# A change to a kernel

A Trainium2 kernel in Tile for eight cores. Each change is traced through the code before it is run; then its result is given, and at the end why.

## The inputs

From the reference program:

~~~python
kernel_name = 'mk_conv_attn_hybrid_d2_conv_nchw512_r4_e19f9f'
~~~

The reference program's inputs, by name, type and shape, before any split over the cores:

~~~text
x: bfloat16 [16, 128, 16, 16]
L0_conv_Wq: bfloat16 [128, 128, 3, 3]
L0_conv_Wk: bfloat16 [128, 128, 3, 3]
L0_conv_Wv: bfloat16 [128, 128, 3, 3]
L0_conv_Wc: bfloat16 [128, 128, 3, 3]
L0_conv_gamma: bfloat16 [128]
L0_conv_beta: bfloat16 [128]
L1_attn_wq_s: bfloat16 [128, 128]
L1_attn_wk_s: bfloat16 [128, 128]
L1_attn_wv_r: bfloat16 [128, 32]
L1_attn_wq_r: bfloat16 [128, 128]
L1_attn_wk_ret: bfloat16 [16, 16]
L1_attn_w_out: bfloat16 [128, 128]
L1_ffn_Wg: bfloat16 [128, 8]
L1_ffn_W1: bfloat16 [8, 128, 512]
L1_ffn_W2: bfloat16 [8, 512, 128]
~~~

## The kernel

This version passes the check below.

~~~python
import numpy as np
import ml_dtypes
from contextlib import ExitStack
from concourse import mybir
import concourse.bass as bass
from concourse.libnrt import PhysicalAddress, get_dma_mask_from_physical, logical_to_physical_core_id
BF = mybir.dt.bfloat16
F32 = mybir.dt.float32
U32 = mybir.dt.uint32
ACT = mybir.ActivationFunctionType
ALU = mybir.AluOpType
AX = mybir.AxisListType
GROUPS = [list(range(8))]
WHY = "the core index is in range(8), so the clamped row is in range"
def input_shard_spec():
    return {}
def _consts():
    p = np.arange(128)
    ident = np.eye(128)
    center = np.eye(128) - 1.0 / 128
    ones = np.full((128, 128), 1.0 / 128)
    maskneg = np.where((p[:, None] % 8) == (p[None, :] // 16), 0.0, -1e30)
    block = ((p[:, None] // 16) == (p[None, :] // 16)).astype(np.float64)
    rep = ((p[:, None] % 16) == (p[None, :] % 16)).astype(np.float64) * (p[:, None] < 16)
    c = np.concatenate([ident, center, ones, maskneg, block, rep], axis=1).astype(ml_dtypes.bfloat16)
    nl = (p // 8) % 2
    g = [(nl == n).astype(np.float32)[:, None] / (64 * 512) * np.ones((1, 128), np.float32) for n in range(2)]
    g.append(np.tile(np.arange(8, dtype=np.float32)[None], (128, 1)))
    return c, np.ascontiguousarray(np.concatenate(g, axis=1).astype(np.float32))
def kernel(tc, ins, outs):
    nc = tc.nc
    out = outs[0]
    x = ins["x"]
    cnp, gnp = _consts()
    cten = nc.inline_tensor(cnp, name="kconst_bf")
    gten = nc.inline_tensor(gnp, name="kconst_g")
    with ExitStack() as es:
        es.enter_context(tc.manual_schedule())
        sb = es.enter_context(tc.sbuf_pool(name="sb", bufs=1))
        wk = es.enter_context(tc.sbuf_pool(name="wk", bufs=2))
        es0 = es.enter_context(ExitStack())
        ps0 = es0.enter_context(tc.psum_pool(name="ps0", bufs=8))
        pid = nc.sync.partition_id()
        pidv = nc.vector.partition_id()
        pidp = nc.gpsimd.partition_id()
        def psP(shape, dt=F32):
            return ps0.tile(shape, dt, name="psP", tag="P", bufs=8)
        cst = sb.tile([128, 6, 128], BF, name="cst")
        xl = sb.tile([128, 16, 4, 16], BF, name="xl")
        wn = [sb.tile([128, 128, 9], BF, name=f"wn{i}") for i in range(4)]
        G = sb.tile([128, 264], F32, name="G")
        wsrc = [ins[w].rearrange("o i a b -> o (i a b)") for w in ("L0_conv_Wq", "L0_conv_Wk", "L0_conv_Wv", "L0_conv_Wc")]
        def wload(eng, i):
            eng.dma_start(out=wn[i][:].rearrange("p a b -> p (a b)"), in_=wsrc[i])
        nc.scalar.dma_start(out=cst[:].rearrange("p a b -> p (a b)")[:, 0:128], in_=cten[:, 0:128])
        wload(nc.scalar, 0)
        nc.scalar.preload_act_table_set("natural_log_exp_and_others")
        start = nc.s_assert_within(nc.sync.snap(2 * pid - 1 + (pid == 0) - (pid == 7)), 0, 12, skip_runtime_bounds_check_because=WHY)
        nc.sync.dma_start(out=xl[:], in_=x.rearrange("n c h w -> c n h w")[:, :, bass.ds(start, 4), :])
        wload(nc.sync, 1)
        wload(nc.sync, 2)
        nc.sync.dma_start(out=cst[:].rearrange("p a b -> p (a b)")[:, 128:768], in_=cten[:, 128:768])
        wload(nc.scalar, 3)
        xo = sb.tile([128, 2, 256], BF, name="xo")
        nc.sync.dma_start(out=xo[:], in_=x.rearrange("n c h w -> c n (h w)")[:, bass.ds(2 * pid, 2), :])
        wqs = sb.tile([128, 8, 16], BF, name="wqs")
        wks = sb.tile([128, 8, 16], BF, name="wks")
        wqr = sb.tile([128, 128], BF, name="wqr")
        wvr = sb.tile([128, 32], BF, name="wvr")
        wout = sb.tile([128, 128], BF, name="wout")
        wkr = sb.tile([16, 16], BF, name="wkr")
        gb = sb.tile([128, 2], BF, name="gb")
        wg = sb.tile([128, 8], BF, name="wg")
        warm = sb.tile([128, 512], BF, name="warm")
        nc.vector.memset(warm[:].bitcast(U32), 0)
        pn = sb.tile([128, 16, 6, 18], BF, name="pn")
        pv = sb.tile([128, 6, 18, 16], BF, name="pv")
        nc.vector.memset(pn[:].rearrange("p a b c -> p (a b c)").bitcast(U32), 0)
        nc.gpsimd.memset(pv[:].rearrange("p a b c -> p (a b c)").bitcast(U32), 0)
        eps5 = sb.tile([128, 1], F32, name="eps5")
        nc.vector.memset(eps5[:], 1e-5)
        nhalf = sb.tile([128, 2], F32, name="nhalf")
        nc.vector.memset(nhalf[:], -0.5)
        rv = nc.s_assert_within(nc.vector.snap(1 + (pidv == 0) - (pidv == 7)), 0, 2, skip_runtime_bounds_check_because=WHY)
        rp = nc.s_assert_within(nc.gpsimd.snap(1 + (pidp == 0) - (pidp == 7)), 0, 2, skip_runtime_bounds_check_because=WHY)
        im = [sb.tile([128, 18, 18], BF, name=f"im{b}") for b in range(2)]
        ev = sb.tile([128, 16, 256], BF, name="ev")
        wqp = sb.tile([128, 8, 32], BF, name="wqp")
        wkp = sb.tile([128, 8, 32], BF, name="wkp")
        rva = [sb.tile([128, 2, 33], BF, name=f"rva{b}") for b in range(2)]
        wcat = sb.tile([128, 160], BF, name="wcat")
        nc.gpsimd.dma_start(out=wqr[:], in_=ins["L1_attn_wq_r"][:, :])
        nc.gpsimd.dma_start(out=wkr[:], in_=ins["L1_attn_wk_ret"][:, :])
        nc.gpsimd.dma_start(out=wvr[:], in_=ins["L1_attn_wv_r"][:, :])
        for b in range(2):
            nc.gpsimd.memset(im[b][:].rearrange("p b c -> p (b c)").bitcast(U32), 0)
        nc.gpsimd.tensor_copy(pv[:, bass.ds(rp, 4), 1:17, :], xl[:].rearrange("c n r w -> c r w n"))
        nc.gpsimd.dma_start(out=G[:], in_=gten[:, :])
        nc.gpsimd.dma_start(out=gb[:, 0:1], in_=ins["L0_conv_gamma"].rearrange("(p o) -> p o", o=1))
        nc.gpsimd.dma_start(out=gb[:, 1:2], in_=ins["L0_conv_beta"].rearrange("(p o) -> p o", o=1))
        nc.sync.dma_start(out=wqs[:].rearrange("p a b -> p (a b)"), in_=ins["L1_attn_wq_s"][:, :])
        nc.sync.dma_start(out=wks[:].rearrange("p a b -> p (a b)"), in_=ins["L1_attn_wk_s"][:, :])
        nc.sync.dma_start(out=wout[:], in_=ins["L1_attn_w_out"][:, :])
        nc.sync.dma_start(out=wg[:], in_=ins["L1_ffn_Wg"][:, :])
        w1 = sb.tile([128, 8, 512], BF, name="w1")
        w2 = sb.tile([128, 8, 4, 128], BF, name="w2")
        for q in range(2):
            s = slice(4 * q, 4 * q + 4)
            nc.sync.dma_start(out=w1[:, s, :], in_=ins["L1_ffn_W1"].rearrange("e d f -> d e f")[:, s, :])
            nc.sync.dma_start(out=w2[:, s, :, :], in_=ins["L1_ffn_W2"].rearrange("e (p k) d -> p e k d", k=4)[:, s, :, :])
        nc.gpsimd.memset(wqp[:].rearrange("p a b -> p (a b)").bitcast(U32), 0)
        nc.gpsimd.memset(wkp[:].rearrange("p a b -> p (a b)").bitcast(U32), 0)
        for b in range(2):
            nc.gpsimd.memset(rva[b][:], 1.0)
        nc.gpsimd.tensor_copy(wcat[:, 128:144], wvr[:, 16:32])
        nc.gpsimd.tensor_tensor(wcat[:, 144:160], wvr[:, 0:16], wvr[:, 16:32], ALU.subtract)
        nc.gpsimd.tensor_copy(wqp[:, :, 0:16], wqs[:])
        nc.gpsimd.tensor_copy(wkp[:, :, 0:16], wks[:])
        gbf = sb.tile([128, 2], F32, name="gbf")
        nc.gpsimd.tensor_copy(gbf[:], gb[:])
        nc.gpsimd.memset(ev[:].rearrange("p a b -> p (a b)").bitcast(U32), 0)
        ident = cst[:, 0, :]
        cent = cst[:, 1, :]
        onesm = cst[:, 2, :]
        mneg = cst[:, 3, :]
        bmask = cst[:, 4, :]
        rep = cst[0:16, 5, :]
        iota = G[:, 256:264]
        wpd = psP([128, 512])
        def dummy(n, m=512, pd=wpd):
            for _ in range(n):
                nc.tensor.matmul(pd[:, 0:m], warm[:, 0:128], warm[:, 0:m], start=True, stop=True)
        wt = [[sb.tile([128, 5 - z, 128], BF, name=f"wt{i}{z}") for z in range(2)] for i in range(4)]
        wtc = [sb.tile([128, n, 128], BF, name=f"wtc{z}") for z, n in enumerate((4, 4, 1))]
        def tap(w, t):
            return w[t // 5][:, t % 5, :]
        def wtrans_pe(i):
            pts = [psP([128, 5 - z, 128], BF) for z in range(2)]
            for t in range(9):
                nc.tensor.transpose(pts[t // 5][:, t % 5, :], wn[i][:, :, t], ident)
            return pts
        def conv_qk(i):
            p = psP([128, 16, 2, 16])
            for t in range(9):
                kh, kw = t // 3, t % 3
                nc.tensor.matmul(p[:], tap(wt[i], t), pn[:, :, 1 + kh:3 + kh, kw:kw + 16], start=(t == 0), stop=(t == 8))
            return p[:].rearrange("c n r w -> c n (r w)")
        nc.vector.tensor_copy(pn[:, :, bass.ds(rv, 4), 1:17], xl[:])
        dummy(7)
        pt0 = wtrans_pe(0)
        nc.scalar.copy(wt[0][0][:], pt0[0][:])
        nc.scalar.copy(wt[0][1][:], pt0[1][:])
        dummy(2)
        pq = conv_qk(0)
        pt1 = wtrans_pe(1)
        nc.scalar.copy(wt[1][0][:], pt1[0][:])
        nc.vector.tensor_copy(wt[1][1][:], pt1[1][:])
        pt2 = wtrans_pe(2)
        q_ = sb.tile([128, 4, 128], BF, name="q_")
        nc.scalar.activation(q_[:].rearrange("c a (n x) -> c a n x", x=8), pq.rearrange("c n (a x) -> c a n x", x=8), ACT.Copy, scale=float(1.0 / np.sqrt(128.0)))
        pk = conv_qk(1)
        nc.vector.tensor_copy(wt[2][1][:], pt2[1][:])
        nc.scalar.copy(wt[2][0][:], pt2[0][:])
        k_ = sb.tile([128, 4, 128], BF, name="k_")
        nc.scalar.copy(k_[:].rearrange("c a (x n) -> c (a x) n", x=8), pk.rearrange("c n w -> c w n"))
        pvt = [psP([128, 2, 128]) for _ in range(2)]
        def conv_v(a):
            r, h = a // 2, a % 2
            for t in range(9):
                kh, kw = t // 3, t % 3
                nc.tensor.matmul(pvt[r][:, h, :], pv[:, 1 + r + kh, kw + 8 * h:kw + 8 * h + 8, :].rearrange("c w n -> c (w n)"), tap(wt[2], t), start=(t == 0), stop=(t == 8))
        conv_v(0)
        pS = [psP([128, 2, 128]) for _ in range(2)]
        for a in range(4):
            nc.tensor.matmul(pS[a // 2][:, a % 2, :], ident, mneg, start=True, stop=False)
            nc.tensor.matmul(pS[a // 2][:, a % 2, :], q_[:, a, :], k_[:, a, :], start=False, stop=True)
        for a in range(1, 4):
            conv_v(a)
        nmax = [sb.tile([128, 2], F32, name=f"nmax{r}") for r in range(2)]
        E = [sb.tile([128, 2, 128], BF, name=f"E{r}") for r in range(2)]
        ssum = [sb.tile([128, 2], F32, name=f"ssum{r}") for r in range(2)]
        rs = [sb.tile([128, 2], F32, name=f"rs{r}") for r in range(2)]
        vt = [sb.tile([128, 2, 128], BF, name=f"vt{r}") for r in range(2)]
        ET = [sb.tile([128, 2, 128], BF, name=f"ET{r}") for r in range(2)]
        a2a = sb.tile([128, 4, 128], BF, name="a2a")
        for r in range(2):
            nc.vector.tensor_reduce(nmax[r][:], pS[r][:], AX.X, ALU.max, negate=True)
        for r in range(2):
            for h in range(2):
                nc.scalar.activation(E[r][:, h, :], pS[r][:, h, :], ACT.Exp, bias=nmax[r][:, h:h + 1], accum_out=ssum[r][:, h:h + 1])
        nc.vector.tensor_copy(vt[0][:], pvt[0][:])
        nc.vector.tensor_copy(vt[1][:], pvt[1][:])
        pK = psP([128, 16])
        nc.tensor.matmul(pK[:], rep, wkr[:], start=True, stop=True)
        pE = [psP([128, 2, 128], BF) for _ in range(2)]
        pV = [psP([128, 2, 128]) for _ in range(2)]
        for r in range(2):
            for h in range(2):
                nc.tensor.transpose(pE[r][:, h, :], E[r][:, h, :], ident)
        nc.vector.tensor_copy(ET[0][:], pE[0][:])
        nc.scalar.copy(ET[1][:], pE[1][:])
        for r in range(2):
            nc.vector.reciprocal(rs[r][:], ssum[r][:])
            for h in range(2):
                nc.tensor.matmul(pV[r][:, h, :], ET[r][:, h, :], vt[r][:, h, :], start=True, stop=True)
        nc.vector.tensor_tensor(a2a[:, 0:2], pV[0][:], rs[0][:].unsqueeze(2).to_broadcast([128, 2, 128]), ALU.mult)
        for h in range(2):
            nc.scalar.activation(a2a[:, 2 + h, :], pV[1][:, h, :], ACT.Copy, scale=rs[1][:, h:h + 1])
        y = sb.tile([128, 512], BF, name="y")
        with tc.collective(replica_groups=GROUPS, shared_outs=[y[:]], sems=1) as cc:
            (rsem,) = cc.sems
            inc = cc.remote_dma_broadcast_einops(y[:], a2a[:].rearrange("p a b -> p (a b)"), remote_sem=rsem, rearrange="R (S a) f -> S (R a) f")
            cc.wait_inc(rsem, inc, acquire=[y[:]])
        cc = es.enter_context(tc.collective(replica_groups=GROUPS, shared_outs=[ev[:]], sems=3))
        wkb = sb.tile([128, 8, 16], BF, name="wkb")
        nc.vector.tensor_tensor(wkb[:], bmask.rearrange("p (a b) -> p a b", a=8), pK[:].unsqueeze(1).to_broadcast([128, 8, 16]), ALU.mult)
        pcs = [psP([128, 4, 128]) for _ in range(2)]
        for t in range(8):
            nc.tensor.matmul(pcs[t // 4][:, t % 4, :], wn[3][:, :, t], cent, start=True, stop=True)
        nc.scalar.copy(wtc[0][:], pcs[0][:])
        pW = psP([128, 2, 128], BF)
        nc.tensor.transpose(pW[:, 0, :], wkb[:].rearrange("p a b -> p (a b)"), ident)
        nc.tensor.transpose(pW[:, 1, :], wqr[:], ident)
        wTT = sb.tile([128, 2, 128], BF, name="wTT")
        nc.vector.tensor_copy(wTT[:], pW[:])
        pc8 = psP([128, 1, 128])
        nc.tensor.matmul(pc8[:, 0, :], wn[3][:, :, 8], cent, start=True, stop=True)
        nc.scalar.copy(wtc[1][:], pcs[1][:])
        nc.scalar.copy(wtc[2][:], pc8[:])
        pt3 = wtrans_pe(3)
        nc.scalar.copy(wt[3][0][:], pt3[0][:])
        nc.scalar.copy(wt[3][1][:], pt3[1][:])
        pU = psP([128, 128])
        nc.tensor.matmul(pU[:], wTT[:, 1, :], wTT[:, 0, :], start=True, stop=True)
        es0.close()
        ps = es.enter_context(tc.psum_pool(name="ps", bufs=2, reuse_waits="tile"))
        def psA(shape, dt=F32):
            return ps.tile(shape, dt, name="psA", tag="A", bufs=2)
        def psC(shape, dt=F32):
            return ps.tile(shape, dt, name="psC", tag="C", bufs=4)
        e2 = [sb.tile([128, 1], F32, name=f"e2{z}") for z in range(2)]
        ysq = sb.tile([128, 512], BF, name="ysq")
        nc.vector.tensor_reduce(e2[0][:], y[:], AX.X, ALU.add)
        nc.scalar.activation(ysq[:], y[:], ACT.Square, accum_out=e2[1][:])
        pT = psC([128, 2, 8, 2, 2, 8], BF)
        for a in range(4):
            nc.tensor.transpose(pT[:, :, :, a // 2, a % 2, :].rearrange("c n R x -> c R n x"), y[:, a * 128:(a + 1) * 128], ident)
        nc.scalar.copy(wcat[:, 0:128], pU[:])
        pG = psC([128, 2, 2])
        for z in range(2):
            for n in range(2):
                nc.tensor.matmul(pG[:, n, z:z + 1], G[:, n * 128:(n + 1) * 128], e2[z][:], start=True, stop=True)
        pdm = psC([128, 512])
        dummy(6, pd=pdm)
        mm = sb.tile([128, 2, 2], F32, name="mm")
        nc.vector.tensor_copy(mm[:], pG[:])
        var = sb.tile([128, 2], F32, name="var")
        for n in range(2):
            nc.vector.scalar_tensor_tensor(var[:, n:n + 1], mm[:, n, 0:1], mm[:, n, 0:1], mm[:, n, 1:2], ALU.mult, ALU.subtract)
        rstd = sb.tile([128, 2], F32, name="rstd")
        nc.scalar.activation(rstd[:], var[:], ACT.Ln, bias=eps5[:], scale=-1.0)
        nc.scalar.activation(rstd[:], rstd[:], ACT.Exp, scale=-0.5)
        z_ = [sb.tile([128, 16, 16], F32, name=f"z{n}") for n in range(2)]
        nc.vector.tensor_scalar(z_[0][:].rearrange("c a b -> c (a b)"), pT[:, 0].rearrange("c R r h x -> c (R r h x)"), mm[:, 0, 0:1], None, ALU.subtract)
        sc = sb.tile([128, 2], F32, name="sc")
        nc.vector.tensor_scalar(sc[:], rstd[:], gbf[:, 0:1], None, ALU.mult)
        nc.vector.tensor_scalar(z_[1][:].rearrange("c a b -> c (a b)"), pT[:, 1].rearrange("c R r h x -> c (R r h x)"), mm[:, 1, 0:1], None, ALU.subtract)
        for n in range(2):
            nc.scalar.activation(im[n][:, 1:17, 1:17], z_[n][:], ACT.Relu, bias=gbf[:, 1:2], scale=sc[:, n:n + 1])
        t1 = [sb.tile([128, 256], F32, name=f"t1{b}") for b in range(2)]
        t1h = [sb.tile([128, 256], BF, name=f"t1h{b}") for b in range(2)]
        t1l = [sb.tile([128, 256], BF, name=f"t1l{b}") for b in range(2)]
        xc = [sb.tile([128, 256], BF, name=f"xc{b}") for b in range(2)]
        xn1 = [sb.tile([128, 256], BF, name=f"xn1{b}") for b in range(2)]
        sqt = [[sb.tile([128, 2, 128], BF, name=f"sq{b}{i}") for i in range(2)] for b in range(2)]
        skt = [sb.tile([128, 2, 256], BF, name=f"sk{b}") for b in range(2)]
        u = [sb.tile([128, 2, 8, 16], F32, name=f"u{b}") for b in range(2)]
        X = [psC([128, 256]) for _ in range(2)]
        ssq = [sb.tile([128, 256], BF, name=f"ssq{b}") for b in range(2)]
        rstt = [sb.tile([128, 256], F32, name=f"rstt{b}") for b in range(2)]
        Q = {}
        def conv(w, p, b, start, taps):
            for t in taps:
                kh, kw = t // 3, t % 3
                nc.tensor.matmul(p.rearrange("c (h w) -> c h w", h=16), w(t), im[b][:, kh:kh + 16, kw:kw + 16], start=(start and t == 0), stop=(t == 8))
        def xconv(b, part):
            if part == 0:
                nc.tensor.matmul(X[b][:], cent, xo[:, b, :], start=True, stop=False)
            conv(lambda t: wtc[t // 4][:, t % 4, :], X[b][:], b, False, range(0, 4) if part == 0 else range(4, 9))
        def pconv(p, b, taps):
            conv(lambda t: tap(wt[3], t), p[:], b, True, taps)
        def square(b):
            nc.scalar.activation(ssq[b][:], X[b][:], ACT.Square)
        def varsum(b):
            Q[b] = psC([128, 256])
            nc.tensor.matmul(Q[b][:], onesm, ssq[b][:], start=True, stop=True)
        def rsqrt(b):
            nc.scalar.activation(rstt[b][:], Q[b][:], ACT.Ln, bias=eps5[:])
            nc.scalar.activation(rstt[b][:], rstt[b][:], ACT.Exp, scale=-0.5)
        def qk_pe(b):
            pq, pk = psC([128, 2, 256]), psC([128, 2, 256])
            for w, p in ((wqp, pq), (wkp, pk)):
                for g in range(2):
                    nc.tensor.matmul(p[:, g], w[:, 4 * g:4 * g + 4, :].rearrange("p a b -> p (a b)"), xc[b][:], start=True, stop=True)
            return pq, pk
        def q_ev(b, i, pq):
            nc.vector.scalar_tensor_tensor(sqt[b][i][:], pq[:, :, i * 128:(i + 1) * 128], 0.25, rstt[b][:, i * 128:(i + 1) * 128].unsqueeze(1).to_broadcast([128, 2, 128]), ALU.mult, ALU.mult)
        def k_ev(b, pk):
            nc.vector.tensor_tensor(skt[b][:], pk[:], rstt[b][:].unsqueeze(1).to_broadcast([128, 2, 256]), ALU.mult)
        def u_pe(b):
            p = psC([128, 2, 256])
            for k in range(2):
                nc.tensor.matmul(p[:, k, 0:160], xn1[b][:, k * 128:(k + 1) * 128], wcat[:], start=True, stop=True)
            return p
        def u_ev(b, p):
            nc.vector.tensor_copy(rva[b][:, :, 0:32], p[:, :, 128:160])
            nc.vector.tensor_copy(u[b][:].rearrange("p a b c -> p a (b c)"), p[:, :, 0:128])
        def t1_ev(b, p):
            nc.vector.tensor_tensor(t1[b][:], p[:], xo[:, b, :], ALU.add)
            nc.gpsimd.tensor_copy(t1h[b][:], t1[b][:])
            nc.gpsimd.tensor_tensor(t1l[b][:], t1[b][:], t1h[b][:], ALU.subtract)
        Es, Rs = {}, {}
        T = [{} for _ in range(4)]
        def sim(v, p):
            b, i = v // 2, v % 2
            pa = psA([128, 2, 2, 2, 128])
            for g in range(2):
                for j in range(2):
                    for k in range(2):
                        o = 64 * p + 32 * k
                        nc.tensor.matmul(pa[:, k, g, j, :], skt[b][o:o + 32, g, j * 128:(j + 1) * 128], sqt[b][i][o:o + 32, g, :], start=True, stop=True)
            Ea = wk.tile([128, 2, 2, 2, 128], BF, name="Ea", bufs=4)
            nc.scalar.activation(Ea[:], pa[:], ACT.Exp)
            Es[v, p] = Ea
        def retr(v, p):
            b = v // 2
            if p == 0:
                Rs[v] = psC([128, 8, 33])
            for g in range(2):
                for k in range(2):
                    h = 4 * g + 2 * p + k
                    for j in range(2):
                        nc.tensor.matmul(Rs[v][:, h, :], Es[v, p][:, k, g, j, :], rva[b][:, j, :], start=(j == 0), stop=(j == 1))
        def tail_a(v):
            R = Rs[v]
            pr = wk.tile([128, 8, 16], F32, name="pr")
            rsm = wk.tile([128, 8], F32, name="rsm", bufs=3)
            dd = wk.tile([128, 8], F32, name="dd", bufs=3)
            nc.vector.tensor_tensor(pr[:], R[:, :, 16:32], u[v // 2][:, v % 2], ALU.mult)
            nc.vector.reciprocal(rsm[:], R[:, :, 32])
            nc.vector.tensor_reduce(dd[:], pr[:], AX.X, ALU.add)
            if v < 3:
                nc.vector.scalar_tensor_tensor(dd[:], dd[:], -0.25, rsm[:], ALU.mult, ALU.mult)
                nc.vector.tensor_scalar(dd[:], dd[:], 80.0, None, ALU.min)
            else:
                nc.vector.tensor_tensor(dd[:], dd[:], rsm[:], ALU.mult)
            o2 = wk.tile([128, 8, 16], F32, name="o2", bufs=3)
            nc.vector.tensor_tensor(o2[:], R[:, :, 0:16], rsm[:].unsqueeze(2).to_broadcast([128, 8, 16]), ALU.mult)
            T[v].update(rsm=rsm, dd=dd, o2=o2)
        def tail_act(v):
            th = wk.tile([128, 8], F32, name="th")
            if v < 3:
                nc.scalar.activation(th[:], T[v]["dd"][:], ACT.Exp)
            else:
                nc.scalar.activation(th[:], T[v]["dd"][:], ACT.Tanh, scale=0.125)
            T[v]["th"] = th
        def tail_b(v):
            R, th, rsm = Rs[v], T[v]["th"], T[v]["rsm"]
            w0 = wk.tile([128, 8], F32, name="w0")
            if v < 3:
                nc.vector.tensor_scalar(th[:], th[:], 1.0, None, ALU.add)
                nc.vector.reciprocal(th[:], th[:])
                nc.vector.tensor_tensor(w0[:], th[:], rsm[:], ALU.mult)
            else:
                nc.vector.tensor_scalar(th[:], th[:], 0.5, 0.5, ALU.mult, ALU.add)
                nc.vector.tensor_tensor(w0[:], th[:], rsm[:], ALU.mult)
            o1 = wk.tile([128, 8, 16], F32, name="o1")
            nc.vector.tensor_tensor(o1[:], R[:, :, 16:32], w0[:].unsqueeze(2).to_broadcast([128, 8, 16]), ALU.mult)
            ob = wk.tile([128, 128], BF, name="ob")
            nc.vector.tensor_tensor(ob[:].rearrange("p (h c) -> p h c", h=8), o1[:], T[v]["o2"][:], ALU.add)
            T[v]["ob"] = ob
        aos, xn2, cws = {}, {}, {}
        def tail_c(v, eng=None):
            pO = psC([128, 128], BF)
            nc.tensor.transpose(pO[:], T[v]["ob"][:], ident)
            aos[v] = sb.tile([128, 128], BF, name=f"ao{v}")
            (eng or nc.vector.tensor_copy)(aos[v][:], pO[:])
        def tail_d(v):
            b, ks = v // 2, slice(128 * (v % 2), 128 * (v % 2) + 128)
            pX = psC([128, 128])
            nc.tensor.matmul(pX[:], t1h[b][:, ks], ident, start=True, stop=False)
            nc.tensor.matmul(pX[:], t1l[b][:, ks], ident, start=False, stop=False)
            T[v]["pX"] = pX
        def tail_e(v):
            pX = T[v]["pX"]
            st = wk.tile([128, 6], F32, name="st")
            mv = wk.tile([128, 2], F32, name="mv")
            nc.tensor.matmul(pX[:], aos[v][:], wout[:], start=False, stop=True)
            nc.vector.bn_stats(st[:], pX[:])
            nc.vector.bn_aggr(mv[:], st[:])
            rst = wk.tile([128, 1], F32, name="rst2")
            nc.vector.tensor_scalar(rst[:], mv[:, 1:2], 1e-5, None, ALU.add)
            nc.gpsimd.tensor_tensor(rst[:], rst[:], nhalf[:, 0:1], ALU.pow)
            T[v].update(mv=mv, rst=rst)
        def tail_f(v):
            xt = wk.tile([128, 128], BF, name="xt")
            nc.vector.tensor_scalar(xt[:], T[v]["pX"][:], T[v]["mv"][:, 0:1], T[v]["rst"][:], ALU.subtract, ALU.mult)
            T[v]["xt"] = xt
        def tail_g(v, eng=None):
            pXT = psC([128, 128], BF)
            nc.tensor.transpose(pXT[:], T[v]["xt"][:], ident)
            xn2[v] = sb.tile([128, 128], BF, name=f"xn2{v}")
            (eng or nc.vector.tensor_copy)(xn2[v][:], pXT[:])
        def router_a(v):
            pL = psC([128, 8])
            nc.tensor.matmul(pL[:], xn2[v][:], wg[:], start=True, stop=True)
            L = wk.tile([128, 8], F32, name="L")
            nc.vector.tensor_copy(L[:], pL[:])
            srt = wk.tile([128, 8], F32, name="srt")
            idx = wk.tile([128, 8], U32, name="idx")
            nc.vector.max(srt[:], L[:])
            d12 = wk.tile([128, 1], F32, name="d12")
            nc.vector.tensor_tensor(d12[:], srt[:, 0:1], srt[:, 1:2], ALU.subtract)
            nc.vector.max_index(idx[:], srt[:], L[:])
            idf = wk.tile([128, 8], F32, name="idf")
            (nc.vector if v == 0 else nc.gpsimd).tensor_copy(idf[:], idx[:])
            T[v].update(d12=d12, idf=idf)
        def router_act(v):
            tw = wk.tile([128, 1], F32, name="tw")
            nc.scalar.activation(tw[:], T[v]["d12"][:], ACT.Tanh, scale=0.5)
            T[v]["tw"] = tw
        def router_b(v):
            eng = nc.vector if v == 0 else nc.gpsimd
            tw, idf = T[v]["tw"], T[v]["idf"]
            w12 = wk.tile([128, 2], F32, name="w12")
            eng.tensor_scalar(w12[:, 0:1], tw[:], 0.5, 0.5, ALU.mult, ALU.add)
            eng.tensor_scalar(w12[:, 1:2], tw[:], -0.5, 0.5, ALU.mult, ALU.add)
            c8 = wk.tile([128, 2, 8], F32, name="c8")
            for z in range(2):
                eng.tensor_scalar(c8[:, z], iota, idf[:, z:z + 1], w12[:, z:z + 1], ALU.is_equal, ALU.mult)
            cws[v] = sb.tile([128, 8], F32, name=f"cw{v}")
            eng.tensor_tensor(cws[v][:], c8[:, 0], c8[:, 1], ALU.add)
        hs_, po_ = {}, {}
        acc = [sb.tile([128, 128], F32, name=f"acc{v}") for v in range(4)]
        accb = [sb.tile([128, 128], BF, name=f"accb{v}") for v in range(4)]
        t3 = [sb.tile([128, 256], BF, name=f"t3{b}") for b in range(2)]
        outv = out.rearrange("n c h w -> c n (h w)")
        def up(s):
            v, e0 = s // 4, 2 * (s % 4)
            pa = psA([128, 2, 4, 128])
            for e in range(2):
                for f in range(4):
                    nc.tensor.matmul(pa[:, e, f, :], w1[:, e0 + e, :].rearrange("p (a k) -> p k a", k=4)[:, f, :], xn2[v][:], start=True, stop=True)
            hs = wk.tile([128, 2, 4, 128], BF, name="hs", bufs=3)
            nc.scalar.activation(hs[:], pa[:], ACT.Silu)
            hs_[s] = hs
        def down(s):
            v, e0 = s // 4, 2 * (s % 4)
            po = psC([128, 2, 128])
            for e in range(2):
                for f in range(4):
                    nc.tensor.matmul(po[:, e, :], hs_[s][:, e, f, :], w2[:, e0 + e, f, :], start=(f == 0), stop=(f == 3))
            po_[s] = po
        def comb(s):
            v, e0 = s // 4, 2 * (s % 4)
            for e in range(2):
                c = cws[v][:, e0 + e:e0 + e + 1]
                if e0 + e == 0:
                    nc.vector.tensor_scalar(acc[v][:], po_[s][:, e], c, None, ALU.mult)
                else:
                    dst = acc[v] if e0 + e < 7 else accb[v]
                    nc.vector.scalar_tensor_tensor(dst[:], po_[s][:, e], c, acc[v][:], ALU.mult, ALU.add)
        def finish(v):
            b, ks = v // 2, slice(128 * (v % 2), 128 * (v % 2) + 128)
            pF = psC([128, 128])
            nc.tensor.matmul(pF[:], wout[:], aos[v][:], start=True, stop=False)
            nc.tensor.matmul(pF[:], accb[v][:], ident, start=False, stop=True)
            nc.vector.tensor_tensor(t3[b][:, ks], pF[:], t1[b][:, ks], ALU.add)
        def gather(z):
            b = 0 if z == 0 else 1
            ks = (slice(0, 256), slice(0, 128), slice(128, 256))[z]
            evb = ev[:].rearrange("p (m b) f -> p b m f", b=2)[:, b]
            rsem = cc.sems[z]
            for arm in tc.SwitchCoreId(engines=[mybir.EngineType.Pool], n=128):
                me = arm.logical % 8
                base = arm.logical - me
                tgt = PhysicalAddress.from_phys(logical_to_physical_core_id(base), arm.pa.node_id)
                if me != 0:
                    mask = get_dma_mask_from_physical(arm.pa.phys, tgt.phys)
                    cc.remote_dma(ev[:, 2 * me + b, ks], t3[b][:, ks], remote_sem=rsem, pid=tgt.pnc, routing_id=tgt.rid, dma_engine_mask=mask)
                else:
                    tot = 0
                    for m in range(1, 8):
                        tot += bin(get_dma_mask_from_physical(logical_to_physical_core_id(base + m), tgt.phys)).count("1")
                    if z == 0:
                        cc.wait_entry_barrier(synchronizes=[ev[:]])
                    cc.wait_inc(rsem, tot, acquire=[evb[:, :, ks]])
            if z != 1:
                ov = outv.rearrange("c (m b) f -> c b m f", b=2)[:, b]
                nc.sync.dma_start(out=ov[:, 0], in_=t3[b][:])
                nc.sync.dma_start(out=ov[:, 1:8], in_=evb[:, 1:8])
        xconv(0, 0)
        xconv(0, 1)
        square(0)
        xconv(1, 0)
        varsum(0)
        nc.vector.tensor_copy(xc[0][:], X[0][:])
        xconv(1, 1)
        rsqrt(0)
        qk0 = qk_pe(0)
        square(1)
        varsum(1)
        rsqrt(1)
        q_ev(0, 0, qk0[0])
        nc.gpsimd.tensor_tensor(xn1[0][:], xc[0][:], rstt[0][:], ALU.mult)
        k_ev(0, qk0[1])
        sim(0, 0)
        nc.vector.tensor_copy(xc[1][:], X[1][:])
        sim(0, 1)
        pu0 = u_pe(0)
        u_ev(0, pu0)
        q_ev(0, 1, qk0[0])
        nc.gpsimd.tensor_tensor(xn1[1][:], xc[1][:], rstt[1][:], ALU.mult)
        qk1 = qk_pe(1)
        k_ev(1, qk1[1])
        q_ev(1, 0, qk1[0])
        retr(0, 0)
        sim(1, 0)
        retr(0, 1)
        pP0 = psC([128, 256])
        pconv(pP0, 0, range(0, 9))
        tail_a(0)
        t1_ev(0, pP0)
        sim(1, 1)
        tail_act(0)
        retr(1, 0)
        pu1 = u_pe(1)
        sim(2, 0)
        tail_b(0)
        u_ev(1, pu1)
        retr(1, 1)
        q_ev(1, 1, qk1[0])
        tail_a(1)
        sim(2, 1)
        tail_c(0)
        tail_d(0)
        tail_act(1)
        tail_e(0)
        tail_b(1)
        retr(2, 0)
        sim(3, 0)
        tail_f(0)
        tail_g(0)
        retr(2, 1)
        tail_a(2)
        sim(3, 1)
        retr(3, 0)
        tail_act(2)
        up(0)
        router_a(0)
        retr(3, 1)
        up(1)
        tail_b(2)
        tail_a(3)
        router_act(0)
        router_b(0)
        tail_act(3)
        down(0)
        comb(0)
        tail_b(3)
        pP1 = psC([128, 256])
        pconv(pP1, 1, range(0, 9))
        t1_ev(1, pP1)
        up(2)
        tail_c(1, nc.scalar.copy)
        tail_d(1)
        tail_e(1)
        down(1)
        comb(1)
        tail_f(1)
        up(3)
        tail_g(1, nc.scalar.copy)
        down(2)
        comb(2)
        router_a(1)
        up(4)
        router_act(1)
        router_b(1)
        down(3)
        comb(3)
        tail_c(2)
        tail_d(2)
        tail_e(2)
        up(5)
        finish(0)
        down(4)
        comb(4)
        tail_f(2)
        tail_c(3)
        tail_d(3)
        tail_e(3)
        up(6)
        tail_g(2)
        down(5)
        comb(5)
        router_a(2)
        tail_f(3)
        up(7)
        router_act(2)
        router_b(2)
        tail_g(3)
        down(6)
        comb(6)
        up(8)
        down(7)
        comb(7)
        up(9)
        finish(1)
        gather(0)
        down(8)
        comb(8)
        router_a(3)
        up(10)
        router_act(3)
        router_b(3)
        down(9)
        comb(9)
        for s in range(11, 16):
            up(s)
            down(s - 1)
            comb(s - 1)
            if s == 13:
                finish(2)
                gather(1)
        down(15)
        comb(15)
        finish(3)
        gather(2)
~~~

## The check

Each version is built for the chip and then run in the instruction-level simulator with its race detector on. The run must end, and the outputs must be finite and agree with the reference within bounds. A version can fail by a data race, a semaphore race, a deadlock, NaN or inf, wrong values, a read of memory that it has not written, or a refusal by the build. The simulator fills memory that was never written with NaN and refuses most reads of bytes that still belong to an earlier tile. Tile gives a tile its slot at its first write; tiles of one tag take their slots in the order in which the code first writes them, while other ready work may be reordered; a deadlock over slots is found when the kernel is built.

## Change 1, to the kernel above

~~~diff
--- before.py
+++ after.py
@@ -40,6 +40,8 @@
         wk = es.enter_context(tc.sbuf_pool(name="wk", bufs=2))
         es0 = es.enter_context(ExitStack())
         ps0 = es0.enter_context(tc.psum_pool(name="ps0", bufs=8))
+        warm = sb.tile([128, 512], BF, name="warm")
+        nc.vector.memset(warm[:].bitcast(U32), 0)
         pid = nc.sync.partition_id()
         pidv = nc.vector.partition_id()
         pidp = nc.gpsimd.partition_id()
@@ -60,7 +62,7 @@
         wload(nc.sync, 1)
         wload(nc.sync, 2)
         nc.sync.dma_start(out=cst[:].rearrange("p a b -> p (a b)")[:, 128:768], in_=cten[:, 128:768])
-        wload(nc.scalar, 3)
+        wload(nc.sync, 3)
         xo = sb.tile([128, 2, 256], BF, name="xo")
         nc.sync.dma_start(out=xo[:], in_=x.rearrange("n c h w -> c n (h w)")[:, bass.ds(2 * pid, 2), :])
         wqs = sb.tile([128, 8, 16], BF, name="wqs")
@@ -71,8 +73,6 @@
         wkr = sb.tile([16, 16], BF, name="wkr")
         gb = sb.tile([128, 2], BF, name="gb")
         wg = sb.tile([128, 8], BF, name="wg")
-        warm = sb.tile([128, 512], BF, name="warm")
-        nc.vector.memset(warm[:].bitcast(U32), 0)
         pn = sb.tile([128, 16, 6, 18], BF, name="pn")
         pv = sb.tile([128, 6, 18, 16], BF, name="pv")
         nc.vector.memset(pn[:].rearrange("p a b c -> p (a b c)").bitcast(U32), 0)
@@ -92,12 +92,12 @@
         nc.gpsimd.dma_start(out=wqr[:], in_=ins["L1_attn_wq_r"][:, :])
         nc.gpsimd.dma_start(out=wkr[:], in_=ins["L1_attn_wk_ret"][:, :])
         nc.gpsimd.dma_start(out=wvr[:], in_=ins["L1_attn_wv_r"][:, :])
+        nc.gpsimd.dma_start(out=G[:], in_=gten[:, :])
         for b in range(2):
             nc.gpsimd.memset(im[b][:].rearrange("p b c -> p (b c)").bitcast(U32), 0)
         nc.gpsimd.tensor_copy(pv[:, bass.ds(rp, 4), 1:17, :], xl[:].rearrange("c n r w -> c r w n"))
-        nc.gpsimd.dma_start(out=G[:], in_=gten[:, :])
-        nc.gpsimd.dma_start(out=gb[:, 0:1], in_=ins["L0_conv_gamma"].rearrange("(p o) -> p o", o=1))
-        nc.gpsimd.dma_start(out=gb[:, 1:2], in_=ins["L0_conv_beta"].rearrange("(p o) -> p o", o=1))
+        nc.scalar.dma_start(out=gb[:, 0:1], in_=ins["L0_conv_gamma"].rearrange("(p o) -> p o", o=1))
+        nc.scalar.dma_start(out=gb[:, 1:2], in_=ins["L0_conv_beta"].rearrange("(p o) -> p o", o=1))
         nc.sync.dma_start(out=wqs[:].rearrange("p a b -> p (a b)"), in_=ins["L1_attn_wq_s"][:, :])
         nc.sync.dma_start(out=wks[:].rearrange("p a b -> p (a b)"), in_=ins["L1_attn_wk_s"][:, :])
         nc.sync.dma_start(out=wout[:], in_=ins["L1_attn_w_out"][:, :])
@@ -116,9 +116,9 @@
         nc.gpsimd.tensor_tensor(wcat[:, 144:160], wvr[:, 0:16], wvr[:, 16:32], ALU.subtract)
         nc.gpsimd.tensor_copy(wqp[:, :, 0:16], wqs[:])
         nc.gpsimd.tensor_copy(wkp[:, :, 0:16], wks[:])
+        nc.gpsimd.memset(ev[:].rearrange("p a b -> p (a b)").bitcast(U32), 0)
         gbf = sb.tile([128, 2], F32, name="gbf")
         nc.gpsimd.tensor_copy(gbf[:], gb[:])
-        nc.gpsimd.memset(ev[:].rearrange("p a b -> p (a b)").bitcast(U32), 0)
         ident = cst[:, 0, :]
         cent = cst[:, 1, :]
         onesm = cst[:, 2, :]
@@ -145,12 +145,12 @@
                 kh, kw = t // 3, t % 3
                 nc.tensor.matmul(p[:], tap(wt[i], t), pn[:, :, 1 + kh:3 + kh, kw:kw + 16], start=(t == 0), stop=(t == 8))
             return p[:].rearrange("c n r w -> c n (r w)")
-        nc.vector.tensor_copy(pn[:, :, bass.ds(rv, 4), 1:17], xl[:])
-        dummy(7)
+        dummy(6)
         pt0 = wtrans_pe(0)
         nc.scalar.copy(wt[0][0][:], pt0[0][:])
-        nc.scalar.copy(wt[0][1][:], pt0[1][:])
-        dummy(2)
+        nc.vector.tensor_copy(wt[0][1][:], pt0[1][:])
+        nc.vector.tensor_copy(pn[:, :, bass.ds(rv, 4), 1:17], xl[:])
+        dummy(3)
         pq = conv_qk(0)
         pt1 = wtrans_pe(1)
         nc.scalar.copy(wt[1][0][:], pt1[0][:])
@@ -238,19 +238,20 @@
             return ps.tile(shape, dt, name="psA", tag="A", bufs=2)
         def psC(shape, dt=F32):
             return ps.tile(shape, dt, name="psC", tag="C", bufs=4)
-        e2 = [sb.tile([128, 1], F32, name=f"e2{z}") for z in range(2)]
+        e2 = sb.tile([128, 2], F32, name="e2")
+        pdm = psC([128, 512])
+        dummy(3, pd=pdm)
         ysq = sb.tile([128, 512], BF, name="ysq")
-        nc.vector.tensor_reduce(e2[0][:], y[:], AX.X, ALU.add)
-        nc.scalar.activation(ysq[:], y[:], ACT.Square, accum_out=e2[1][:])
+        nc.vector.tensor_reduce(e2[:, 0:1], y[:], AX.X, ALU.add)
+        nc.scalar.activation(ysq[:], y[:], ACT.Square, accum_out=e2[:, 1:2])
         pT = psC([128, 2, 8, 2, 2, 8], BF)
         for a in range(4):
             nc.tensor.transpose(pT[:, :, :, a // 2, a % 2, :].rearrange("c n R x -> c R n x"), y[:, a * 128:(a + 1) * 128], ident)
         nc.scalar.copy(wcat[:, 0:128], pU[:])
         pG = psC([128, 2, 2])
-        for z in range(2):
-            for n in range(2):
-                nc.tensor.matmul(pG[:, n, z:z + 1], G[:, n * 128:(n + 1) * 128], e2[z][:], start=True, stop=True)
-        pdm = psC([128, 512])
+        dummy(2, pd=pdm)
+        for n in range(2):
+            nc.tensor.matmul(pG[:, n, :], G[:, n * 128:(n + 1) * 128], e2[:], start=True, stop=True)
         dummy(6, pd=pdm)
         mm = sb.tile([128, 2, 2], F32, name="mm")
         nc.vector.tensor_copy(mm[:], pG[:])
@@ -349,7 +350,7 @@
             nc.vector.tensor_tensor(pr[:], R[:, :, 16:32], u[v // 2][:, v % 2], ALU.mult)
             nc.vector.reciprocal(rsm[:], R[:, :, 32])
             nc.vector.tensor_reduce(dd[:], pr[:], AX.X, ALU.add)
-            if v < 3:
+            if v < 2:
                 nc.vector.scalar_tensor_tensor(dd[:], dd[:], -0.25, rsm[:], ALU.mult, ALU.mult)
                 nc.vector.tensor_scalar(dd[:], dd[:], 80.0, None, ALU.min)
             else:
@@ -359,7 +360,7 @@
             T[v].update(rsm=rsm, dd=dd, o2=o2)
         def tail_act(v):
             th = wk.tile([128, 8], F32, name="th")
-            if v < 3:
+            if v < 2:
                 nc.scalar.activation(th[:], T[v]["dd"][:], ACT.Exp)
             else:
                 nc.scalar.activation(th[:], T[v]["dd"][:], ACT.Tanh, scale=0.125)
@@ -367,7 +368,7 @@
         def tail_b(v):
             R, th, rsm = Rs[v], T[v]["th"], T[v]["rsm"]
             w0 = wk.tile([128, 8], F32, name="w0")
-            if v < 3:
+            if v < 2:
                 nc.vector.tensor_scalar(th[:], th[:], 1.0, None, ALU.add)
                 nc.vector.reciprocal(th[:], th[:])
                 nc.vector.tensor_tensor(w0[:], th[:], rsm[:], ALU.mult)
@@ -516,122 +517,134 @@
         k_ev(0, qk0[1])
         sim(0, 0)
         nc.vector.tensor_copy(xc[1][:], X[1][:])
-        sim(0, 1)
         pu0 = u_pe(0)
         u_ev(0, pu0)
+        sim(0, 1)
+        nc.gpsimd.tensor_tensor(xn1[1][:], xc[1][:], rstt[1][:], ALU.mult)
         q_ev(0, 1, qk0[0])
-        nc.gpsimd.tensor_tensor(xn1[1][:], xc[1][:], rstt[1][:], ALU.mult)
         qk1 = qk_pe(1)
         k_ev(1, qk1[1])
         q_ev(1, 0, qk1[0])
+        sim(1, 0)
         retr(0, 0)
-        sim(1, 0)
+        pP0 = psC([128, 256])
+        pconv(pP0, 0, range(0, 4))
+        sim(1, 1)
         retr(0, 1)
-        pP0 = psC([128, 256])
-        pconv(pP0, 0, range(0, 9))
+        pconv(pP0, 0, range(4, 9))
         tail_a(0)
+        q_ev(1, 1, qk1[0])
+        pu1 = u_pe(1)
+        u_ev(1, pu1)
+        tail_act(0)
+        sim(2, 0)
+        retr(1, 0)
         t1_ev(0, pP0)
-        sim(1, 1)
-        tail_act(0)
-        retr(1, 0)
-        pu1 = u_pe(1)
-        sim(2, 0)
+        pP1 = psC([128, 256])
+        pconv(pP1, 1, range(0, 4))
         tail_b(0)
-        u_ev(1, pu1)
+        sim(2, 1)
         retr(1, 1)
-        q_ev(1, 1, qk1[0])
+        pconv(pP1, 1, range(4, 9))
         tail_a(1)
-        sim(2, 1)
+        sim(3, 0)
+        retr(2, 0)
+        tail_d(0)
         tail_c(0)
-        tail_d(0)
         tail_act(1)
+        sim(3, 1)
         tail_e(0)
+        retr(2, 1)
+        t1_ev(1, pP1)
         tail_b(1)
-        retr(2, 0)
-        sim(3, 0)
+        retr(3, 0)
+        retr(3, 1)
         tail_f(0)
         tail_g(0)
-        retr(2, 1)
         tail_a(2)
-        sim(3, 1)
-        retr(3, 0)
-        tail_act(2)
         up(0)
         router_a(0)
-        retr(3, 1)
         up(1)
+        router_act(0)
+        tail_d(1)
+        tail_c(1)
+        tail_act(2)
+        up(2)
+        tail_e(1)
+        down(0)
+        router_b(0)
+        comb(0)
+        up(3)
+        tail_f(1)
+        down(1)
         tail_b(2)
+        tail_g(1)
+        comb(1)
+        up(4)
+        down(2)
+        router_a(1)
+        comb(2)
         tail_a(3)
-        router_act(0)
-        router_b(0)
-        tail_act(3)
-        down(0)
-        comb(0)
-        tail_b(3)
-        pP1 = psC([128, 256])
-        pconv(pP1, 1, range(0, 9))
-        t1_ev(1, pP1)
-        up(2)
-        tail_c(1, nc.scalar.copy)
-        tail_d(1)
-        tail_e(1)
-        down(1)
-        comb(1)
-        tail_f(1)
-        up(3)
-        tail_g(1, nc.scalar.copy)
-        down(2)
-        comb(2)
-        router_a(1)
-        up(4)
+        up(5)
         router_act(1)
         router_b(1)
+        tail_act(3)
         down(3)
         comb(3)
-        tail_c(2)
         tail_d(2)
-        tail_e(2)
-        up(5)
+        tail_c(2, nc.scalar.copy)
+        up(6)
+        tail_b(3)
         finish(0)
         down(4)
+        tail_e(2)
         comb(4)
+        up(7)
         tail_f(2)
+        down(5)
+        tail_g(2)
+        comb(5)
+        up(8)
+        router_a(2)
+        down(6)
+        comb(6)
+        up(9)
+        tail_d(3)
         tail_c(3)
-        tail_d(3)
-        tail_e(3)
-        up(6)
-        tail_g(2)
-        down(5)
-        comb(5)
-        router_a(2)
-        tail_f(3)
-        up(7)
         router_act(2)
         router_b(2)
-        tail_g(3)
-        down(6)
-        comb(6)
-        up(8)
         down(7)
+        tail_e(3)
         comb(7)
-        up(9)
+        up(10)
+        tail_f(3)
         finish(1)
         gather(0)
         down(8)
         comb(8)
+        tail_g(3)
+        up(11)
         router_a(3)
-        up(10)
+        down(9)
+        comb(9)
+        up(12)
         router_act(3)
         router_b(3)
-        down(9)
-        comb(9)
-        for s in range(11, 16):
-            up(s)
-            down(s - 1)
-            comb(s - 1)
-            if s == 13:
-                finish(2)
-                gather(1)
+        down(10)
+        comb(10)
+        up(13)
+        down(11)
+        comb(11)
+        up(14)
+        finish(2)
+        gather(1)
+        down(12)
+        comb(12)
+        up(15)
+        down(13)
+        comb(13)
+        down(14)
+        comb(14)
         down(15)
         comb(15)
         finish(3)
~~~

### Trace

1. The hunks in order:
 - `warm` and its memset move to the top of the kernel.
 - `wload(…, 3)` moves from the scalar queue to sync.
 - The `G` load moves before the `im` memsets. The two `gb` loads go from gpsimd to scalar.
 - The `ev` memset moves ahead of `gbf`.
 - `dummy` counts change, the copy of `wt[0][1]` goes to vector, and the `pn` copy follows it.
 - `e2` becomes one [128,2] tile. `pdm` becomes the first tag C tile. `pG` is written by two matmuls of N=2.
 - The tail switches to Tanh for v=2 (`v < 2`).
 - The main sequence is reordered. This touches tag C (4 slots), tag A (2 slots), `Ea`, `hs` and the `wk` tiles.

2. Front loads. `warm` is written by its memset before `dummy(6)` reads it. `wn[3]` is first read at the `pcs` matmuls, and the tracked write is its sync DMA. `gb` is read by the `gbf` copy after both scalar DMAs in the code. Could those DMAs need a cast, which the Trainium skill's DMA page allows only from GpSimd? Other inputs such as `x` and `L1_ffn_Wg` reach BF tiles through sync. The printed input list gives gamma as bfloat16 too.

3. `pn`. Vector runs the `wt[0][1]` copy, which needs PE transposes. Those need `wn[0]`, `ident` and `dummy(6)`, none of which needs the `pn` copy. The copy into `pn[:, :, bass.ds(rv, 4), 1:17]` still stands in the code before `conv_qk(0)`. No cycle and no unwritten read arise.

4. Statistics. `tensor_reduce` writes `e2[:, 0:1]` and the Square writes `e2[:, 1:2]`, so both columns are written before the matmul. `pG[:, n, :]` takes [128,2] with z as the column, as `mm[:, n, 0:1]` and `mm[:, n, 1:2]` expect. Each matmul has start and stop set, so the second one's clearing of bits in the bank harms no open sum (PSUM page of the Trainium skill).

5. `pdm` is now opened, as `pT` already was, before `wcat[:, 0:128]` copies `pU` out of the closed pool. Might either sit in the bank of `pU` and wait on the scalar copy? That copy stands behind the `wt[3]` copies and the Square, which need `pt3` and `y`, not the new tiles. The wait would end, so there is no cycle.

6. Tanh for v=2. `dd*rsm` with scale 0.125 gives 0.5+0.5·tanh(0.125x), which equals 1/(1+exp(-0.25x)). All three branches change together, so values agree.

7. Data order. `xn1[1]` follows `xc[1]` and `rsqrt(1)`. `q_ev(1, 1)` precedes `sim(3, 0)`. `u_ev(1)` precedes `tail_a(2)` and `retr(2, 0)`. `tail_g(1)` precedes `up(4)`, `tail_g(2)` precedes `up(8)`, `tail_g(3)` precedes `up(12)`. Each `router_b(v)` precedes `comb(4v)`. `finish(0)` follows `comb(3)`, `finish(1)` follows `comb(7)`, `finish(2)` follows `comb(11)`. Every producer is ahead of its reader.

8. SBUF rotation. `hs` with 3 slots: at `up(2)` 0,1,2 are live; `up(3)` follows `down(0)`; `up(15)` follows `down(12)`, with 13,14,15 live. `Ea` with 4 slots: at `sim(1,0)` three are live, and at `sim(3,0)` the live ones are (2,0),(2,1),(3,0). Both fit. Tag A is drained by an activation directly after each fill.

9. Tag C, first stretch, by live tiles in code order. `pdm`, `pT`, `pG` make 3. At `varsum(1)` the live ones are `X[1]`, `pq0`, `pk0`, `Q1`, 4. At the first `pconv(pP0…)` they are `pq1`, `Rs[0]`, `pP0`, 3. At `u_pe(1)`, after `q_ev(1, 1, …)`, they are `Rs[0]`, `pP0`, `pu1`. At `pconv(pP1, 1, range(0, 4))`, after `t1_ev(0, pP0)`, they are `Rs[0]`, `Rs[1]`, `pP1`. All fit if slots come from a free pool. Strict rotation would already stall the old code at `Rs[1]`, whose slot would be that of `pq1`, still to be read by `q_ev(1, 1)`. A free pool therefore holds.

10. Tag C, the middle: `tail_b(0)`, `sim(2, 1)`, `retr(1, 1)`, `pconv(pP1, 1, range(4, 9))`, `tail_a(1)`, `sim(3, 0)`, `retr(2, 0)`, `tail_d(0)`, `tail_c(0)`. `tail_b(0)` ends `Rs[0]`. `retr(2, 0)` opens `Rs[2]`, making `Rs[1]`, `pP1`, `Rs[2]`. `tail_d(0)` opens `pX` for v=0, the fourth. `tail_c(0)` then writes `pO`, a fifth.

11. Is one of the four released before that? `Rs[1]` is last read in `tail_b(1)`, `pP1` in `t1_ev(1, pP1)`, `Rs[2]` in `tail_b(2)`, and `pX` in `tail_f(0)`. All four stand after `tail_c(0)`. The PE transpose into `pO` therefore lacks a slot. On vector the next line is `aos[0]` from `pO`, then `bn_stats`, and only then `t1_ev(1, pP1)` and `tail_b(1)`. In code order vector waits for PE and PE waits for vector.

12. Could reordering break it? `t1_ev(1, pP1)` needs only the finished `pP1` and `xo`, so a scheduler free to move it ahead would free a slot. The kernel enters `tc.manual_schedule()`, which points to code order on each engine; its exact freedom is not printed. The old sequence stays within four at every point: `Rs[0]`, `Rs[1]`, `pq1`, `pu1` was its peak there.

13. The remaining stretch: `tail_c(1)` has `Rs[2]`, `Rs[3]`, `pX`, `pO`, 4; `down(0)` has `Rs[2]`, `Rs[3]`, `pX`, `po`, 4. After `tail_b(2)` the count falls, and `finish(0)` sees two. No other excess appears.

14. Weighing: values, writers and SBUF slots all hold. The one fault is the fifth live C tile at `tail_c(0)`, where `pO` needs a slot released only by vector work behind its own reader. With the code order kept, the build should find this cycle; only a freely moved `t1_ev(1, pP1)` would avert it. The forecast is a slot deadlock, with some doubt over reordering.

Verdict before the run: it deadlocks (chance of passing: 37 in 100).

### Result

The version deadlocked.

~~~text
concourse.bass_interp.DeadlockException: Deadlock detected!
Tile psC_721 (needed by I-722, InstMatmult from kernel.py::386) is waiting for a slot of tag 'C' of pool 'ps' (bufs=4); all of that tag's slots are held by psC_639, psC_651, psC_709, psC_718.
If the tiles on a line above must be live at the same time, raise bufs= for their tag or give some of them another tag.
Core 0, ins I-724, InstTensorCopy from kernel.py::388 deadlocked waiting for instruction I-722, InstMatmult from kernel.py::386 to complete in instruction I-724
Core 0, ins I-728, InstMatmult from kernel.py::332 deadlocked waiting for instruction I-722, InstMatmult from kernel.py::386 to start in instruction I-728
Core 0, ins I-729, InstMatmult from kernel.py::332 deadlocked waiting for instruction I-728, InstMatmult from kernel.py::332 to start in instruction I-729
Core 0, ins I-730, InstMatmult from kernel.py::332 deadlocked waiting for instruction I-728, InstMatmult from kernel.py::332 to start in instruction I-730
Core 0, ins I-732, InstMatmult from kernel.py::332 deadlocked waiting for instruction I-728, InstMatmult from kernels/tile
~~~

## Trying a fix

Steps 10 and 11 found this fault. psC_721 is their `pO`, with I-722 its transpose and I-724 the copy into `aos[0]`; psC_639, psC_651, psC_709 and psC_718 are likely `Rs[1]`, `pP1`, `Rs[2]` and `pX`. A repair must release `pP1` before `tail_c(0)`.

~~~diff
--- before.py
+++ after.py
@@ -550,4 +550,5 @@
         sim(3, 0)
         retr(2, 0)
+        t1_ev(1, pP1)
         tail_d(0)
         tail_c(0)
@@ -556,5 +557,4 @@
         tail_e(0)
         retr(2, 1)
-        t1_ev(1, pP1)
         tail_b(1)
         retr(3, 0)
~~~

`t1_ev(1, pP1)` needs only `xo` and the convolution finished by `pconv(pP1, 1, range(4, 9))`, so vector can read `pP1` ahead of `aos[0]`. At `tail_c(0)` the live C tiles become `Rs[1]`, `Rs[2]`, `pX`, `pO`: four. Later peaks, at `tail_c(1)` and `down(0)`, are also four, and `Ea`, `hs` and tag A fit. The remaining risk is a race or value fault that the deadlock hid; the recount shows none. Chance of passing: 88 in 100.

The patched version passed the check.

The pass confirms that the patch cures the fault; the patched version was not run on a chip. It gives up having the `aos[0]` copy and `bn_stats` ahead of `t1_ev(1, pP1)` on vector. The try's "must release `pP1` before `tail_c(0)`" is too strong: `tail_c(0)` ahead of `tail_d(0)`, as in the kernel, also counts to four. No run tested each hunk of the change alone.

## Why change 1 failed

The deciding rule, which the message shows: a tile needs a free slot of its tag at its first write, and in this kernel the vector work queued behind the blocked copy was not moved ahead to free one. The former kernel wrote `pP1` only after `tail_b(3)`, so it was not live at `tail_c(0)`, and it opened `pX` only after the copy of `pO`.

On a chip. The build stops while the instructions are being ordered, so no program exists and nothing reaches a chip.

The trace in hindsight. The forecast was right, and by the real cause; steps 10 and 11 decided it.

Step 14 is false in "only a freely moved `t1_ev(1, pP1)` would avert it": `tail_b(1)` needs `Rs[1]`, the result of `tail_act(1)` and the tiles of `tail_a(1)`, nothing from `pO`, so moving it ahead would free `Rs[1]` as well.

Step 12 left open how far the order may move and rested on a guess about `tc.manual_schedule()`; the result settles that no such move happened here. The patched version bears out step 13 for slots: it keeps the later sequence and does not stall. The pass also agrees with step 2 on gamma's dtype.

To carry over. When a reordering opens an accumulator tile earlier, list the live tiles of its tag at each later first write, and check, for each one that would exceed `bufs`, that the last use of some live tile can finish without waiting for the blocked write or for anything queued behind it on its engine. A release that stands later in the code is enough if it runs on an engine that nothing blocked holds and its inputs do not wait for the blocked write or for anything queued behind it.
